# A change to a kernel

A Trainium2 kernel in raw Bass. Each change is traced through the code before it is run; then its result is given, and at the end why.

## The inputs

From the reference program:

~~~python
kernel_name = 'mk_metaformer_d4_conv_nchw256_r4_7619d2'
~~~

The reference program's inputs, by name, type and shape:

~~~text
x: float32 [16, 64, 24, 24]
L0_conv_w1: float32 [8, 64]
L0_conv_b1: float32 [8]
L0_conv_w2: float32 [64, 8]
L0_conv_b2: float32 [64]
L0_ffn_gate_w: float32 [64, 8]
L0_ffn_gate_b: float32 [8]
L0_ffn_W1: float32 [8, 64, 128]
L0_ffn_b1: float32 [8, 128]
L0_ffn_W2: float32 [8, 128, 64]
L0_ffn_b2: float32 [8, 64]
L1_conv_w1: float32 [8, 64]
L1_conv_b1: float32 [8]
L1_conv_w2: float32 [2, 128, 8]
L1_conv_b2: float32 [2, 128]
L1_ffn_Wr: float32 [64, 8]
L1_ffn_br: float32 [8]
L1_ffn_ln_g: float32 [8, 64]
L1_ffn_ln_b: float32 [8, 64]
L1_ffn_W1: float32 [8, 64, 256]
L1_ffn_b1: float32 [8, 256]
L1_ffn_W2: float32 [8, 256, 64]
L1_ffn_b2: float32 [8, 64]
L2_conv_w1: float32 [32, 64]
L2_conv_w2: float32 [64, 32]
L2_conv_w_enc: float32 [1, 64]
L2_conv_b_enc: float32 [1]
L2_ffn_router_w: float32 [8, 64]
L2_ffn_w1: float32 [8, 682, 64]
L2_ffn_w2: float32 [8, 64, 682]
L2_ffn_w3: float32 [8, 682, 64]
L3_conv_weight: float32 [64, 1, 3, 3]
L3_conv_bias: float32 [64]
L3_ffn_router_w: float32 [8, 64]
L3_ffn_w1: float32 [8, 682, 64]
L3_ffn_w2: float32 [8, 64, 682]
L3_ffn_w3: float32 [8, 682, 64]
~~~

## The kernel

This version passes the check below. Parts that the changes do not touch are left out, as marked.

~~~python
import numpy as np
import concourse.bass as bass
from concourse import mybir
from contextlib import ExitStack
FP32 = mybir.dt.float32
FP16 = mybir.dt.float16
I32 = mybir.dt.int32
ALU = mybir.AluOpType
ACT = mybir.ActivationFunctionType
AX = mybir.AxisListType
ds = bass.ds
B, C, HW = 16, 64, 24
# ... lines 13 to 23 left out
UNROLL = 4
JOIN = 3
TILES = -(-((TOPK * NTOK + E * (ROWS - 1)) // ROWS) // UNROLL) * UNROLL
# ... lines 27 to 85 left out
def program(nc, I, konst, out):
    ctx = ExitStack()
    with ctx:
        def sb(name, shape, dt=FP32):
            return ctx.enter_context(nc.sbuf_tensor(name, shape, dt))
        def sem(name):
            return ctx.enter_context(nc.semaphore(name))
# ... lines 93 to 164 left out
        names = ("const_ld small_ld zeroed rows_zero x_ld0 x_ld1 dve_chain consts_done xin_ps xin_done centred squared "
# ... lines 166 to 169 left out
                 "first_added xT_ps xT_done h_ps s_ready hp_ready y_grp y_done "
                 "stage_ld0 stage_ld1 stage_used wt_ps w_hi w_lo gelu_ready prod_ready hi_ready conv_done res_ps stored "
# ... lines 172 to 175 left out
        y_st = [sem(f"y_st{i}") for i in range(UNROLL)]
# ... lines 177 to 180 left out
            return 6 * (k + 1) if 0 <= k < 4 else 24 + 3 * (k - 3) if k >= 4 else 3 * (k + 1)
        SMALL = 16 * (2 * 20 + 3)
        NZERO = HALVES * -(-(TILES * ROWS // P * RW) // (NT * RW))
        G = [1, 1, 3, 3]
        order = [(l, h) for l in range(NL) for h in range(HALVES)]
        def n_of(l, h):
            return l * HALVES + h
        def group_base(l, h):
            return sum(G[a] * TILES for a, b in order[:n_of(l, h)])
        def tile_base(l, h):
            return n_of(l, h) * TILES
        LOOPS = TILES // UNROLL
        assert (LOOPS - 2) % JOIN == 0
        def experts(eng, h, i, tiles=range(-1, WORD - 1)):
            w = eng.value_load(eid[h][0:1, ds(i, 1)], min_val=0, max_val=E ** WORD - 1)
            return {k: eng.snap((w >> (3 * (k + 1))) & (E - 1), min_val=0, max_val=E - 1) for k in tiles}
        def middle(eng, body):
            with eng.Fori(0, (LOOPS - 2) // JOIN) as i:
                for j in range(JOIN):
                    body(i * JOIN + (j + 1))
        def split_base(l, h):
# ... lines 202 to 209 stand in the diff
            if s4 % 2 == 0:
                return [xn[:, 2 * (9 * m + t) + q, :] for t in range(4)] + [mx[:, 0, 2 * m + q, :]]
            return [mx[:, 1, 2 * m + q, :]] + [xn[:, 2 * (9 * m + 5 + t) + q, :] for t in range(4)]
        def pair(t, j):
            return t[:, 2 * j:2 * j + 2, :].rearrange("p q c -> p (q c)")
        def words(h):
            return rowsb[h][:, :, :].rearrange("p t c -> p (t c)").bitcast(I32)
        def gate_column(h):
            return words(h).bitcast(FP32).rearrange("p (t c) -> p t c", c=RW // 2)[:, :, RW // 2 - 1]
        def gain_view(v):
            m, k = divmod(v, 3)
            t0 = 9 * m + (0, 4, 5)[k]
            return t0, t0 + (4, 1, 4)[k]
        NV = 6
        GAIN_BANKS = [(6, 7), (0, 1), (2, 3), (4, 5)]
        def small_weights():
            small, later = [], []
            for q in range(2):
                cq, hq = slice(q * C, (q + 1) * C), slice(q * 8, (q + 1) * 8)
                small += [
                    (sc("c0w1")[cq, hq], I["L0_conv_w1"].rearrange("o c -> c o")),
# ... lines 231 to 255 left out
            return small, later
        @block.sync
        def _(sp):
            turn = Turn()
            sp.dma_start(K[:, :], konst).then_inc(s["const_ld"], 16)
            for h in range(HALVES):
                for q in range(2):
                    b0 = h * HB + q * QS
                    dst = (xn, tmp)[h][q * C:(q + 1) * C, :, :].rearrange("p t c -> p (t c)").rearrange(
                        "p (s n) -> p s n", s=QS)
                    sp.dma_start(dst, I["x"][b0:b0 + QS].rearrange("s c a b -> c s (a b)")).then_inc(s[f"x_ld{h}"], 16)
            for l in (0, 1):
                sp.dma_start(w2_in[l].rearrange("p (e k c) -> p e k c", e=E, c=C),
                             I[f"L{l}_ffn_W2"].rearrange("e (k p) c -> p e k c", p=P)).then_inc(s["b_ld"], 16)
                sp.dma_start(b2R[l][:, :], I[f"L{l}_ffn_b2"].rearrange("e c -> (e c)").partition_broadcast(P)
                             ).then_inc(s["b_ld"], 16)
            sp.dma_start(act[0][0:E, 0:P], I["L0_ffn_b1"]).then_inc(s["b_ld"], 16)
            sp.dma_start(act[1][0:2 * E, 0:P], I["L1_ffn_b1"].rearrange("e (k p) -> (e k) p", p=P)).then_inc(s["b_ld"], 16)
            for d in range(2):
                sp.dma_start(act[0][0:E, P + d * C:P + (d + 1) * C], I["L1_ffn_ln_g"]).then_inc(s["b_ld"], 16)
                sp.dma_start(act[1][0:E, P + d * C:P + (d + 1) * C], I["L1_ffn_ln_b"]).then_inc(s["b_ld"], 16)
            for l, w in ((0, H0), (1, H1)):
# ... lines 278 to 285 stand in the diff
                        sp.wait_ge(s["wt_ps"], (l - 2) * WT_BANKS + wt_after(k - 2))
                    if k < 4:
                        w = I[f"L{l}_ffn_{('w1', 'w3')[k // 2]}"][4 * (k % 2):4 * (k % 2 + 1)]
                        v = stage[k % 2][0:CH, :].rearrange("p (k e d c) -> p k e d c", k=NCH, e=4, d=2)
                        for c in range(NCH):
                            for d in range(2):
                                sp.dma_start(v[:, c, :, d, :], w[:, CH_AT[c]:CH_AT[c] + CH, :].rearrange("e p c -> p e c")
                                             ).then_inc(s[f"stage_ld{k % 2}"], 16)
                    else:
                        w = I[f"L{l}_ffn_w2"][4 * (k - 4):4 * (k - 3)]
                        sp.dma_start(stage[k % 2][0:C, 0:4 * H2].rearrange("p (e n) -> p e n", e=4),
                                     w.rearrange("e c n -> c e n")).then_inc(s[f"stage_ld{k % 2}"], 16)
# ... lines 298 to 310 stand in the diff
                    sp.wait_ge(s["y_done"], i * UNROLL + (tb + k + 1))
                    sp.dma_start(y_d[h][ds((i * UNROLL + k) * ROWS, ROWS), :].rearrange(
                        "(p s) c -> p (s c)", s=SUB), ysb[k][:, :]).then_inc(y_st[k], 16)
                sp.wait_ge(s["first_sent"], 16 * NT * (n + 1))
                sp.wait_ge(s["second_sent"], 16 * NT * (n + 1))
                for k in range(UNROLL):
                    load(0, 0, k)
                for k in range(ahead):
                    load(UNROLL, 0, k)
                def body(i, first=False, last=False):
                    for k in range(UNROLL):
                        if not (last and k + ahead >= UNROLL):
                            load(UNROLL + ahead, i, k)
                        if k > 0:
                            store(i, k - 1)
                        elif not first:
                            store(i - 1, UNROLL - 1)
                body(0, first=True)
                with sp.Fori(1, LOOPS - 2) as i:
                    body(i)
                body(LOOPS - 2, last=True)
                for k in range(UNROLL + 1):
# ... lines 333 to 341 stand in the diff
                    sp.wait_ge(s["t_done"], (NL * HALVES + HALVES + h + 1) * len(TB))
                    src = (xn, tmp)[h][q * C:(q + 1) * C, :, :].rearrange("p t c -> p (t c)").rearrange(
                        "p (s n) -> p s n", s=QS)
                    sp.dma_start(out[b0:b0 + QS].rearrange("s c a b -> c s (a b)"), src).then_inc(s["stored"], 16)
            sp.wait_ge(s["stored"], 16 * 2 * HALVES)
        @block.gpsimd
        def _(pool):
            pool.memset(S[:, :], 0.0).then_inc(s["zeroed"], 1)
            pool.memset(rowsb[0][:, :, :], 0.0).then_inc(s["rows_zero"], 1)
            pool.memset(onef[:, :], 1.0).then_inc(s["rows_zero"], 1)
            pool.wait_ge(s["rows_zero"], 2)
            for h in range(HALVES):
                pool.wait_ge(s[f"x_ld{h}"], 32)
            for h in range(HALVES):
                flat = rows_d[h].rearrange("(p r) c -> p (r c)", p=P)
                per = TILES * ROWS // P * (RW // 2)
                for a in range(0, per, NT * RW // 2):
                    w = min(NT * RW // 2, per - a)
                    pool.dma_start(flat[:, a:a + w], words(0)[:, 0:w]).then_inc(s["table_zero"], 16)
            pool.wait_ge(s["table_zero"], 16 * NZERO)
            def scatter(l, h):
                n = n_of(l, h)
# ... lines 364 to 373 left out
            def gather(l, h):
                n = n_of(l, h)
                for k in range(UNROLL):
                    pool.wait_ge(y_st[k], 16 * LOOPS * (n + 1))
# ... lines 378 to 391 left out
        def _(a):
# ... lines 393 to 434 left out
                    a.wait_ge(s["xn_ready"], 2 * NP * n_of(l, h) + NP + p + 1)
                    a.activation(rowsb[h][:, t0:t1, 0:C], xn[:, t0:t1, :], ACT.Copy).then_inc(s["split_hi"], 1)
                a.wait_ge(s["logit_shift"], turn(s["logit_shift"]))
                a.activation(ex[:, :], ex[:, :], ACT.Exp).then_inc(s["exp_ready"], 1)
            def wprep():
                for k in range(2):
                    for b in range(12):
                        a.wait_ge(s["wt_ps"], turn(s["wt_ps"]))
                        dst = (gA, uA)[k][:, b * 4 * CH:(b + 1) * 4 * CH]
                        a.activation(dst, PB[b % 4][:, 0:4 * CH], ACT.Copy, scale=WSCALE).then_inc(s["w_hi"], 1)
                for k in range(2):
                    for b in range(2):
                        a.wait_ge(s["wt_ps"], turn(s["wt_ps"]))
                        a.activation(dV[:, (2 * k + b) * 8:(2 * k + b + 1) * 8, 0, :], PB[4 + (3 * k + b) % 2][0:CH, :].rearrange(
                            "p (k c) -> p k c", c=C), ACT.Copy, scale=WSCALE).then_inc(s["w_hi"], 1)
                    turn(s["wt_ps"])
            def moe01(l, h):
                gb = group_base(l, h)
                chunks = l + 1
                def body(i):
                    es = experts(a, h, i, range(UNROLL))
# ... lines 456 to 463 stand in the diff
                            for dst in (hid[k % 2], hid_hl[k]):
                                ins = a.activation(dst[:, o], PB[k][:, o], ACT.Gelu, scale=1.0 / WSCALE, bias=b1)
                        ins.then_inc(s["gelu_ready"], 1)
                body(0)
                middle(a, body)
                body(LOOPS - 1)
            def moe23(l, h):
                gb, tb = group_base(l, h), tile_base(l, h)
                g0, sb_ = group_base(2, 0), split_base(l, h)
                def silu(i, k, g):
                    q = k * G[l] + g
                    w = i * (UNROLL * G[l]) + (gb + q)
                    a.wait_ge(s["h_ps"], w + 1)
                    if g < SPLIT:
                        a.wait_ge(s["hp_ready"], i * (UNROLL * SPLIT) + (g0 + sb_ + (k - 1) * SPLIT + g + 1))
                    else:
                        a.wait_ge(s["y_grp"], w + 1 - 2 * G[l])
                    a.activation(hold(k, g)[0:CH, :], PB[q % 2][0:CH, :], ACT.Silu, scale=1.0 / WSCALE
                                 ).then_inc(s["s_ready"], 1)
                def high(i, k, g):
                    w = i * (UNROLL * G[l]) + (gb + k * G[l] + g)
                    a.wait_ge(s["prod_ready"], w + 1 - g0)
                    a.wait_ge(s["y_grp"], w + 1 - G[l])
                    a.activation(hl[g][0:CH, 0:2 * ROWS], hold(k, g)[0:CH, :], ACT.Copy).then_inc(s["hi_ready"], 1)
                def take(i, k, t):
                    r = (k + t) % UNROLL
                    a.wait_ge(s["xT_ps"], i * UNROLL + (tb + k + t + 1))
                    a.wait_ge(s["y_done"], i * UNROLL + (tb + k + t - UNROLL + 1))
                    gv = xs[r][:, :].bitcast(FP32).rearrange("p (s c) -> p s c", s=SUB)[:, :, RW // 2 - 1]
                    a.activation(gt[r][:, :], gv, ACT.Copy, scale=1.0 / WSCALE ** 2)
                    a.activation(xT[r][:, :], PB[6 + r % 2][:, :].bitcast(FP16)[:, 0:ROWS], ACT.Copy
                                 ).then_inc(s["xT_done"], 1)
# ... lines 496 to 502 left out
                                take(i, k, 2)
                take(0, 0, 0)
                take(0, 1, 0)
                body(0)
                middle(a, body)
                body(LOOPS - 1, last=True)
            def first_weights():
                for l, w in ((0, H0), (1, H1)):
                    if l == 0:
                        a.wait_ge(s["stage_ld0"], 32)
                    else:
                        a.wait_ge(s["w01_done"], 1)
                    a.activation(wA[l][:, :], stage[l][:, 0:E * w], ACT.Copy, scale=WSCALE).then_inc(s["w_hi"], 1)
                a.wait_ge(s["b_ld"], 16 * 10)
                for l in (0, 1):
                    a.activation(wD[l][:, :].rearrange("p (k s c) -> p k s c", s=2, c=C)[:, :, 0, :],
                                 w2_in[l].rearrange("p (k c) -> p k c", c=C), ACT.Copy, scale=WSCALE).then_inc(s["w_hi"], 1)
            a.wait_ge(s["zeroed"], 1)
            for dst, src in small_weights()[0]:
                a.dma_start(dst, src, allow_slow_non_contiguous=True).then_inc(s["small_ld"], 16)
            for l in range(NL):
                for h in range(HALVES):
# ... lines 525 to 534 stand in the diff
            def link(ins):
                ins.then_inc(s["dve_chain"], 1)
                v.wait_ge(s["dve_chain"], turn(s["dve_chain"]))
            def bc(ap, m):
                return ap.unsqueeze(2).broadcast_to([ap.shape[0], ap.shape[1], m])
            def bt(ap, m):
                return ap.unsqueeze(1).broadcast_to([ap.shape[0], m, ap.shape[1]])
            def ln(xh, eps, added=None):
                for p, (t0, t1) in enumerate(PARTS):
                    if added is not None:
                        v.wait_ge(second_added[p], 16 * (t1 - t0) * (added + 1))
                    link(v.tensor_reduce(st[:, 0, t0:t1], xh[:, t0:t1, :], AX.X, ALU.add))
                    link(v.tensor_scalar(st[:, 1, t0:t1], st[:, 0, t0:t1], 1.0 / C, None, ALU.mult))
                    v.tensor_tensor(xn[:, t0:t1, :], xh[:, t0:t1, :], bc(st[:, 1, t0:t1], C), ALU.subtract
                                    ).then_inc(s["centred"], 1)
                for t0, t1 in PARTS:
                    v.wait_ge(s["squared"], turn(s["squared"]))
                    ins = v.tensor_reduce(st[:, 0, t0:t1], tmp[:, t0:t1, :], AX.X, ALU.add)
                link(ins)
                v.tensor_scalar(st[:, 2, :], st[:, 0, :], 1.0 / C, eps, ALU.mult, ALU.add).then_inc(s["var_ready"], 1)
                v.wait_ge(s["std_ready"], turn(s["std_ready"]))
                link(v.reciprocal(st[:, 4, :], st[:, 3, :]))
# ... lines 557 to 771 left out
            def wprep():
                for k in range(2):
                    for b in range(12):
                        v.wait_ge(s["w_hi"], turn(s["w_hi"]))
                        hi = (gA, uA)[k][:, b * 4 * CH:(b + 1) * 4 * CH]
                        lo = (gB, uB)[k][:, b * 4 * CH:(b + 1) * 4 * CH]
                        v.scalar_tensor_tensor(lo, PB[b % 4][:, 0:4 * CH], WSCALE, hi, ALU.mult, ALU.subtract
                                               ).then_inc(s["w_lo"], 1)
                for k in range(2):
                    for b in range(2):
                        v.wait_ge(s["w_hi"], turn(s["w_hi"]))
                        at = slice((2 * k + b) * 8, (2 * k + b + 1) * 8)
                        v.scalar_tensor_tensor(dV[:, at, 1, :], PB[4 + (3 * k + b) % 2][0:CH, :].rearrange(
                            "p (k c) -> p k c", c=C), WSCALE, dV[:, at, 0, :], ALU.mult, ALU.subtract).then_inc(s["w_lo"], 1)
                    v.wait_ge(s["wt_ps"], turn(s["wt_ps"], 27 if k == 0 else 3))
                    v.tensor_scalar(dF[:, k * 512:(k + 1) * 512], PB[4 + (3 * k + 2) % 2][0:CH, :], WSCALE, None, ALU.mult
                                    ).then_inc(s["w_lo"], 1)
                v.wait_ge(s["w_lo"], turn(s["w_lo"], 30))
                last = dF[0:OVERLAP, :].rearrange("p (e k c) -> p e k c", e=E, k=NFU)[:, :, NFU - 1, :]
                v.memset(last, 0.0).then_inc(s["w_lo"], 1)
                turn(s["w_lo"])
            def moe(l, h):
                n, tb, gb = n_of(l, h), tile_base(l, h), group_base(l, h)
# ... lines 795 to 802 stand in the diff
                        ins = v.tensor_tensor(y, src, bt(b2R[l][:, ds(e * C, C)], SUB), ALU.add)
                    else:
                        src = PB[4 + k % 2][:, 0:SUB * 2 * C].rearrange("p (u s c) -> p u c s", u=SUB, s=2)
                        ins = v.tensor_reduce(y, src, AX.X, ALU.add)
                    ins.then_inc(s["b_done"], 1)
                    v.wait_ge(s["b_done"], t + 4)
                    v.tensor_tensor(ysb[k][:, :].rearrange("p (u c) -> p u c", u=SUB), y, bc(gt[k][:, :], C), ALU.mult
                                    ).then_inc(s["y_done"], 1)
                def take(i, k, t):
                    r = (k + t) % UNROLL
# ... lines 813 to 819 stand in the diff
                    v.wait_ge(s["gelu_ready"], i * UNROLL + (gb + k + 1))
                    w = (l + 1) * ROWS
                    p = hid_hl[k]
                    v.tensor_tensor(p[:, 2 * ROWS:2 * ROWS + w], hid[k % 2][:, 0:w], p[:, 0:w], ALU.subtract
                                    ).then_inc(s["hp_ready"], 1)
                def body01(i, last=False, first=False):
                    es = experts(v, h, i, range(0 if first else -1, UNROLL if last else UNROLL - 1))
                    for k in range(UNROLL):
                        split(i, k)
                        if k > 0:
                            evict(i, k - 1, es[k - 1])
                        elif not first:
                            evict(i - 1, UNROLL - 1, es[-1])
                        if not (last and k + AHEAD >= UNROLL):
                            take(i, k, AHEAD)
                    if last:
                        evict(i, UNROLL - 1, es[UNROLL - 1])
                g0, sb_ = group_base(2, 0), split_base(l, h)
                def product(i, k, g):
                    q = k * G[l] + g
                    p = hold(k, g)[0:CH, :]
                    v.wait_ge(s["s_ready"], i * (UNROLL * G[l]) + (gb + q + 1 - g0))
                    v.tensor_tensor(p, PB[2 + q % 2][0:CH, :], p, ALU.mult).then_inc(s["prod_ready"], 1)
                def low(i, k, g):
                    v.wait_ge(s["hi_ready"], i * (UNROLL * SPLIT) + (sb_ + k * SPLIT + g + 1))
                    v.tensor_tensor(hl[g][0:CH, 2 * ROWS:4 * ROWS], hold(k, g)[0:CH, :], hl[g][0:CH, 0:2 * ROWS], ALU.subtract
                                    ).then_inc(s["hp_ready"], 1)
# ... lines 847 to 856 left out
                if l < 2:
# ... lines 858 to 861 left out
                    body01(LOOPS - 1, last=True)
                else:
                    body23(0, first=True)
                    middle(v, body23)
                    body23(LOOPS - 1)
                    evict(LOOPS - 1, UNROLL - 2)
                    evict(LOOPS - 1, UNROLL - 1)
# ... lines 869 to 885 left out
                    v.wait_ge(s["w_hi"], turn(s["w_hi"]))
                    wv = wD[l][:, :].rearrange("p (k s c) -> p k s c", s=2, c=C)
                    v.scalar_tensor_tensor(wv[:, :, 1, :], w2_in[l].rearrange("p (k c) -> p k c", c=C), WSCALE, wv[:, :, 0, :],
                                           ALU.mult, ALU.subtract).then_inc(s["stage_used"], 1)
                    v.tensor_scalar(b2R[l][:, :], b2R[l][:, :], WSCALE, None, ALU.mult)
                v.wait_ge(s["small_ld"], SMALL)
                v.tensor_scalar(wencb[:, :], kc("blk"), sc("c2we"), None, ALU.mult).then_inc(s["b_done"], 1)
            v.wait_ge(s["const_ld"], 16)
            v.tensor_copy(id16[:, :], ident)
            v.tensor_copy(tri16[:, :], kc("tri"))
            v.memset(one16[:, :], 1.0)
            v.tensor_scalar(i15[:, :], kc("i2"), 1.5, None, ALU.mult).then_inc(s["consts_done"], 1)
            for h in range(HALVES):
                for b, (j0, j1) in enumerate(TB):
                    v.wait_ge(s["xin_ps"], turn(s["xin_ps"]))
                    xv = x[h][:, 2 * j0:2 * j1, :].rearrange("p t c -> p (t c)")
                    v.tensor_copy(xv, PB[b][:, 0:(j1 - j0) * P]).then_inc(s["xin_done"], 1)
            v.wait_ge(s["xin_done"], turn(s["xin_done"], HALVES * len(TB)))
            v.wait_ge(s["rows_zero"], 2)
            v.wait_ge(s["consts_done"], 1)
            for l in range(NL):
                for h in range(HALVES):
# ... lines 908 to 917 stand in the diff
        @block.tensor
        def _(pe):
            turn = Turn()
            def wait_part(n, norm, j):
                for p, (t0, _) in enumerate(PARTS):
                    if 2 * j == t0:
                        pe.wait_ge(s["xn_ready"], NP * (2 * n + norm) + p + 1)
            def transposes(src, sem_ps, n=None, norm=0, last=None):
                for b, (j0, j1) in enumerate(TB):
                    if n is not None:
                        wait_part(n, norm, j0)
                    for p, (t0, t1) in enumerate(PARTS):
                        if last is not None and 2 * j0 == t0:
                            pe.wait_ge(second_added[p], 16 * (t1 - t0) * (last + 1))
                    for j in range(j0, j1):
                        ins = pe.transpose(PB[b][:, (j - j0) * P:(j - j0 + 1) * P], src(j), ident)
                    ins.then_inc(sem_ps, 1)
            def conv0(n):
                pe.wait_ge(s["mixed_ready"], turn(s["mixed_ready"]))
                for smp in range(HB):
                    ops = pieces(*divmod(smp, QS))
# ... lines 939 to 941 left out
                for smp in range(HB):
                    q, s4 = divmod(smp, QS)
                    ops = pieces(q, s4)
# ... lines 945 to 1025 left out
                transposes(lambda j: flat[:, j * P:(j + 1) * P], s["res_ps"])
            def route(l, h):
                pe.wait_ge(s["applied"], n_of(l, h) + 1)
                transposes(lambda j: pair(xn, j), s["t_ps"], n_of(l, h), 1)
                flat = tmp[:, :, :].rearrange("p t c -> p (t c)")
                for b, (j0, j1) in enumerate(TB):
                    pe.wait_ge(s["t_done"], turn(s["t_done"]))
                    for j in range(j0, j1):
                        ins = pe.matmul(PB[5][:, j * 16:(j + 1) * 16], flat[:, j * P:(j + 1) * P], sc(f"r{l}"),
                                        start=True, stop=True)
                ins.then_inc(s["logits_ps"], 1)
                pe.wait_ge(s["onehot_ready"], turn(s["onehot_ready"]))
                pe.matmul(PB[6][:, 0:E * NT], tri16[:, :], mt[:, :], start=True, stop=True)
                pe.matmul(PB[7][:, 0:E * NT], one16[:, :], mt[:, :], start=True, stop=True).then_inc(s["rank_ps"], 1)
            def prep(l, h):
                n = n_of(l, h)
                if n > 0:
                    pe.wait_ge(s["route_ready"], n)
                if l == 0:
                    pe.wait_ge(s["xn_ready"], NP * (2 * n + 1))
                (conv0, conv1, conv2, conv3)[l](n)
                route(l, h)
# ... lines 1048 to 1053 stand in the diff
                    vv = stage[k % 2][0:CH, :].rearrange("p (k e m) -> p e k m", k=NCH, e=4)
                    for b in range(6):
                        n = 6 * k + b
                        if n >= 4:
                            pe.wait_ge(s["w_lo"], lo + n - 3)
                        for i in range(4):
                            e, c = divmod(4 * b + i, NCH)
                            ins = pe.matmul(PB[n % 4][:, i * CH:(i + 1) * CH], vv[:, e, c, :], ident[0:CH, 0:CH],
                                            start=True, stop=True)
                        ins.then_inc(s["wt_ps"], 1)
                for k in range(2):
                    stage_n[k] += 1
                    pe.wait_ge(s[f"stage_ld{k}"], 16 * stage_n[k])
                    for b in range(3):
                        n = 3 * k + b
                        if n >= 2:
                            pe.wait_ge(s["w_lo"], lo + 24 + n - 1)
                        for i in range(8):
                            e, c = divmod(8 * b + i, NSP) if b < 2 else (i // NFU, NSP + i % NFU)
                            src = stage[k][0:C, e * H2 + CH_AT[c]:e * H2 + CH_AT[c] + CH]
                            ins = pe.transpose(PB[4 + n % 2][0:CH, i * C:(i + 1) * C], src, ident[0:C, 0:C])
                        ins.then_inc(s["wt_ps"], 1)
                turn(s["w_lo"], 31)
                pe.wait_ge(s["w_lo"], lo + 31)
            def moe(l, h):
                n, tb, gb = n_of(l, h), tile_base(l, h), group_base(l, h)
                g_ = G[l]
                g0 = group_base(2, 0)
                width = (H0, H1)[l] if l < 2 else 0
                def turn_rows(i, k, t):
# ... lines 1084 to 1090 stand in the diff
                    ins.then_inc(s["xT_ps"], 1)
                def up01(i, k, t, e):
                    r = (k + t) % UNROLL
                    pe.wait_ge(s["xT_done"], i * UNROLL + (tb + k + t + 1))
                    for c in range(l + 1):
                        o = slice(c * ROWS, (c + 1) * ROWS)
                        at = ds(e * width + c * P, P)
                        pe.matmul(PB[r][:, o], wA[l][:, at], xT[r][:, :], start=True, stop=False)
                        ins = pe.matmul(PB[r][:, o], wB[l][:, at], xT[r][:, :], start=False, stop=True)
                    ins.then_inc(s["h_ps"], 1)
                def down01(i, k, e):
                    pe.wait_ge(s["hp_ready"], i * UNROLL + (gb + k + 1))
                    y = PB[4 + k % 2]
                    for c in range(l + 1):
                        at = (e * (l + 1) + c) * (2 * C)
                        high, low = wD[l][:, ds(at, C)], wD[l][:, ds(at + C, C)]
                        for part, w in ((0, low), (0, high), (2 * ROWS, high)):
                            for u in range(SUB):
                                col = part + c * ROWS + u * P
                                ins = pe.matmul(y[:, u * C:(u + 1) * C], hid_hl[k][:, col:col + P], w,
                                                start=(c == 0 and u == 0 and w is low), stop=(c == l and part > 0),
                                                skip_group_check=True)
                    ins.then_inc(s["y_grp"], 1)
                def body01(i, last=False):
                    es = experts(pe, h, i, range(UNROLL if last else UNROLL + 2))
                    for k in range(UNROLL):
                        if not (last and k + AHEAD >= UNROLL):
                            turn_rows(i, k, AHEAD)
                        if not (last and k + 2 >= UNROLL):
                            up01(i, k, 2, es[k + 2])
                        down01(i, k, es[k])
                def up23(i, k, g, e):
# ... lines 1123 to 1129 stand in the diff
                            at = ds(e * (NCH * CH) + (2 * g + c) * CH, CH)
                            pe.matmul(PB[bank][0:CH, o], w[0][:, at], xT[k][:, :], start=True, stop=False)
                            ins = pe.matmul(PB[bank][0:CH, o], w[1][:, at], xT[k][:, :], start=False, stop=True)
                    ins.then_inc(s["h_ps"], 1)
                def down23(i, k, g, e):
                    if g < SPLIT:
                        pe.wait_ge(s["hp_ready"], i * (UNROLL * SPLIT) + (g0 + split_base(l, h) + k * SPLIT + g + 1))
                    else:
                        pe.wait_ge(s["prod_ready"], i * (UNROLL * g_) + (gb + k * g_ + g + 1 - g0))
                    y = PB[4 + k % 2]
                    for c in range(2):
                        if g < SPLIT:
                            w = dW[:, ds(e * (NSP * 2 * C) + (2 * g + c) * 2 * C, 2 * C)]
                        else:
                            w = dF[:, ds(e * (NFU * C) + (2 * (g - SPLIT) + c) * C, C)]
                        for u in range(SUB):
                            col = c * ROWS + u * P
                            o = u * 2 * C
                            if g < SPLIT:
                                pe.matmul(y[:, o:o + 2 * C], hl[g][0:CH, col:col + P], w,
                                          start=(g == 0 and c == 0 and u == 0), stop=False, skip_group_check=True)
                                ins = pe.matmul(y[:, o:o + C], hl[g][0:CH, 2 * ROWS + col:2 * ROWS + col + P],
# ... lines 1152 to 1155 left out
                    ins.then_inc(s["y_grp"], 1)
                def body23(i, first=False, last=False):
                    es = experts(pe, h, i, range(0 if first else -1, UNROLL))
                    for k in range(UNROLL):
                        if not (last and k + 2 >= UNROLL):
                            turn_rows(i, k, 2)
                        for g in range(g_):
# ... lines 1163 to 1167 left out
                    if last:
                        for g in range(g_):
                            down23(i, UNROLL - 1, g, es[UNROLL - 1])
                pe.wait_ge(s["route_ready"], 2 * (l + 1))
                if l < 2:
# ... lines 1173 to 1179 left out
                    body01(LOOPS - 1, last=True)
                else:
# ... lines 1182 to 1185 left out
                    body23(LOOPS - 1, last=True)
# ... lines 1187 to 1192 left out
                pe.transpose(PB[5][:, 128 + E:128 + 2 * E], act[1][0:E, P:2 * P], ident[0:E, 0:E]).then_inc(s["b_ps"], 1)
                pe.wait_ge(s["b_done"], 1)
                pe.wait_ge(s["stage_ld1"], 32)
                for e in range(E):
                    for c in range(2):
                        at = e * H1 + c * P
                        ins = pe.matmul(PB[6][:, 2 * e + c:2 * e + c + 1], stage[1][0:C, at:at + P], lnT[0:C, E + e:E + e + 1],
                                        start=True, stop=True)
                ins.then_inc(s["l1b_ps"], 1)
            pe.wait_ge(s["const_ld"], 16)
            for h in range(HALVES):
                pe.wait_ge(s[f"x_ld{h}"], 32)
                src = (xn, tmp)[h][:, :, :].rearrange("p t c -> p (t c)")
                for b, (j0, j1) in enumerate(TB):
                    if h:
                        pe.wait_ge(s["xin_done"], b + 1)
                    for j in range(j0, j1):
                        ins = pe.transpose(PB[b][:, (j - j0) * P:(j - j0 + 1) * P], src[:, j * P:(j + 1) * P], ident)
                    ins.then_inc(s["xin_ps"], 1)
            for l in range(NL):
                for h in range(HALVES):
# ... lines 1214 to 1223 stand in the diff
                    pe.wait_ge(s["t_done"], turn(s["t_done"], len(TB)))
                transposes(lambda j: pair(x[h], j), s["t_ps"], last=n_of(NL - 1, h))
_NAMES = ["x"] + [f"L0_conv_{n}" for n in ("w1", "b1", "w2", "b2")] + \
    [f"L0_ffn_{n}" for n in ("gate_w", "gate_b", "W1", "b1", "W2", "b2")] + \
    [f"L1_conv_{n}" for n in ("w1", "b1", "w2", "b2")] + \
    [f"L1_ffn_{n}" for n in ("Wr", "br", "ln_g", "ln_b", "W1", "b1", "W2", "b2")] + \
    [f"L2_conv_{n}" for n in ("w1", "w2", "w_enc", "b_enc")] + [f"L2_ffn_{n}" for n in ("router_w", "w1", "w2", "w3")] + \
    ["L3_conv_weight", "L3_conv_bias"] + [f"L3_ffn_{n}" for n in ("router_w", "w1", "w2", "w3")]
def kernel(**inputs):
    import concourse.bacc as bacc
    from concourse.bass_utils import run_bass_kernel_spmd
    nc = bacc.Bacc("TRN2", target_bir_lowering=False, num_devices=1)
    arrays, aps = {}, {}
    for name in _NAMES:
        arr = np.ascontiguousarray(inputs[name])
        arrays[f"in_{name}"] = arr
        aps[name] = nc.dram_tensor(f"in_{name}", arr.shape, mybir.dt.from_np(arr.dtype), kind="ExternalInput").ap()
    k = constants()
    arrays["konst"] = k
    konst = nc.dram_tensor("konst", k.shape, FP32, kind="ExternalInput").ap()
    out = nc.dram_tensor("out", (B, C, HW, HW), FP32, kind="ExternalOutput").ap()
# ... lines 1245 to 1247 left out
~~~

## The check

Each version is built for the chip and then run in the instruction-level simulator with its race detector on. The run must end, and the outputs must be finite and agree with the reference within bounds. A version can fail by a data race, a semaphore race, a deadlock, NaN or inf, wrong values, a read of memory that it has not written, or a refusal by the build. The simulator fills memory that was never written with NaN and refuses most reads of bytes that still belong to an earlier tile.

## Change 1, to the kernel above

~~~diff
--- before.py
+++ after.py
@@ -202,8 +202,8 @@
             return (n_of(l, h) - n_of(2, 0)) * TILES * SPLIT
         def hold(k, g):
             return prod[g if g < SPLIT else SPLIT + k % 2]
-        def wait_from(eng, semaphore, value, floor):
-            if not isinstance(value, int) or value > floor:
+        def wait_from(eng, semaphore, value):
+            if not isinstance(value, int) or value > 0:
                 eng.wait_ge(semaphore, value)
         def pieces(q, s4):
             m = s4 // 2
@@ -278,8 +278,8 @@
                 for d in range(2):
                     sp.dma_start(stage[l][d * C:(d + 1) * C, 0:E * w].rearrange("p (e n) -> p e n", e=E),
                                  I[f"L{l}_ffn_W1"].rearrange("e d n -> d e n")).then_inc(s[f"stage_ld{l}"], 16)
-            def load_stage(l):
-                for k in range(6):
+            def load_stage(l, pieces):
+                for k in pieces:
                     if l == 2 and k < 2:
                         sp.wait_ge(s["stage_used"], 2)
                     else:
@@ -298,13 +298,13 @@
             sp.wait_ge(s["zeroed"], 1)
             for dst, src in small_weights()[1]:
                 sp.dma_start(dst, src, allow_slow_non_contiguous=True).then_inc(s["small_ld"], 16)
-            load_stage(2)
+            load_stage(2, range(2))
             def moe(l, h):
                 n, tb = n_of(l, h), tile_base(l, h)
                 ahead = AHEAD if l < 2 else 2
                 def load(t, i, k):
                     r = (k + t) % UNROLL
-                    wait_from(sp, s["xT_done"], i * UNROLL + (tb + k + t - UNROLL + 1), 0)
+                    wait_from(sp, s["xT_done"], i * UNROLL + (tb + k + t - UNROLL + 1))
                     sp.dma_start(xs[r][:, :].bitcast(I32), rows_d[h][ds((i * UNROLL + (k + t)) * ROWS, ROWS), :].rearrange(
                         "(p s) c -> p (s c)", s=SUB)).then_inc(xs_ld[r], 16)
                 def store(i, k):
@@ -333,9 +333,12 @@
                     store(*divmod((LOOPS - 1) * UNROLL - 1 + k, UNROLL))
             for l in range(NL):
                 if l == 3:
-                    load_stage(3)
+                    load_stage(3, range(2, 6))
                 for h in range(HALVES):
                     moe(l, h)
+                if l == 0:
+                    load_stage(2, range(2, 6))
+                    load_stage(3, range(2))
             for h in range(HALVES):
                 for q in range(2):
                     b0 = h * HB + q * QS
@@ -456,8 +459,8 @@
                     for k in range(UNROLL):
                         v = i * UNROLL + (gb + k)
                         a.wait_ge(s["h_ps"], v + 1)
-                        wait_from(a, s["hp_ready"], v - 1, 0)
-                        wait_from(a, s["y_grp"], v - 3, 0)
+                        wait_from(a, s["hp_ready"], v - 1)
+                        wait_from(a, s["y_grp"], v - 3)
                         for c in range(chunks):
                             o = slice(c * ROWS, (c + 1) * ROWS)
                             b1 = b1T[l][:, ds(es[k] * chunks + c, 1)]
@@ -525,10 +528,12 @@
                     prep(l, h)
                     if l == 0 and h == 0:
                         first_weights()
-                if l in (0, 3):
+                if l == 3:
                     wprep()
                 for h in range(HALVES):
                     (moe01 if l < 2 else moe23)(l, h)
+                if l == 0:
+                    wprep()
         @block.vector
         def _(v):
             turn = Turn()
@@ -795,8 +800,8 @@
                 def evict(i, k, e=None):
                     t = i * UNROLL + (tb + k)
                     v.wait_ge(s["y_grp"], i * (UNROLL * G[l]) + (gb + (k + 1) * G[l]))
-                    wait_from(v, y_st[k], i * 16 + 16 * LOOPS * n, 0)
-                    wait_from(v, s["y_done"], t - 1, 0)
+                    wait_from(v, y_st[k], i * 16 + 16 * LOOPS * n)
+                    wait_from(v, s["y_done"], t - 1)
                     y = yb[k % 2][:, :].rearrange("p (u c) -> p u c", u=SUB)
                     if l < 2:
                         src = PB[4 + k % 2][:, 0:SUB * C].rearrange("p (u c) -> p u c", u=SUB)
@@ -813,7 +818,7 @@
                     v.wait_ge(s["xT_ps"], i * UNROLL + (tb + k + t + 1))
                     gv = xs[r][:, :].bitcast(FP32).rearrange("p (s c) -> p s c", s=SUB)[:, :, RW // 2 - 1]
                     if t == UNROLL - 1:
-                        wait_from(v, s["y_done"], i * UNROLL + (tb + k), 0)
+                        wait_from(v, s["y_done"], i * UNROLL + (tb + k))
                     v.tensor_scalar(gt[r][:, :], gv, 1.0 / WSCALE, None, ALU.mult)
                     v.tensor_copy(xT[r][:, :], PB[6 + r % 2][:, :].bitcast(FP16)[:, 0:ROWS]).then_inc(s["xT_done"], 1)
                 def split(i, k):
@@ -908,10 +913,12 @@
                     prep(l, h)
                     if l == 0 and h == 0:
                         first_weights()
-                if l in (0, 3):
+                if l == 3:
                     wprep()
                 for h in range(HALVES):
                     moe(l, h)
+                if l == 0:
+                    wprep()
             for h in range(HALVES):
                 flat = (xn, tmp)[h][:, :, :].rearrange("p t c -> p (t c)")
                 tr_out(flat)
@@ -1048,6 +1055,7 @@
             stage_n = [2, 2]
             def wprep(l):
                 lo = turn(s["w_lo"], 0)
+                pe.wait_ge(s["y_done"], tile_base(1, 0) if l == 0 else tile_base(l, 0))
                 for k in range(4):
                     stage_n[k % 2] += 2 * NCH
                     pe.wait_ge(s[f"stage_ld{k % 2}"], 16 * stage_n[k % 2])
@@ -1084,7 +1092,7 @@
                     r = (k + t) % UNROLL
                     pe.wait_ge(xs_ld[r], i * 16 + 16 * (LOOPS * n + 1 + (k + t) // UNROLL))
                     if t == 0 or (l >= 2 and isinstance(i, int)):
-                        wait_from(pe, s["xT_done"], i * UNROLL + (tb + k + t - 1), 0)
+                        wait_from(pe, s["xT_done"], i * UNROLL + (tb + k + t - 1))
                     bank = PB[6 + r % 2][:, :].bitcast(FP16)
                     for u in range(SUB):
                         ins = pe.transpose(bank[:, u * P:(u + 1) * P], xs[r][:, u * RW:u * RW + P], id16[:, :])
@@ -1123,7 +1131,7 @@
                     q = k * g_ + g
                     if g == 0:
                         pe.wait_ge(s["xT_done"], i * UNROLL + (tb + k + 1))
-                    wait_from(pe, s["prod_ready"], i * (UNROLL * g_) + (gb + q - 1 - group_base(2, 0)), 0)
+                    wait_from(pe, s["prod_ready"], i * (UNROLL * g_) + (gb + q - 1 - group_base(2, 0)))
                     for c in range(2):
                         for w, bank in (((gA, gB), q % 2), ((uA, uB), 2 + q % 2)):
                             o = slice(c * ROWS, (c + 1) * ROWS)
@@ -1214,10 +1222,12 @@
                     prep(l, h)
                     if l == 0 and h == 0:
                         first_weights()
-                if l in (0, 3):
+                if l == 3:
                     wprep(l)
                 for h in range(HALVES):
                     moe(l, h)
+                if l == 0:
+                    wprep(l)
             pe.wait_ge(s["y_done"], tile_base(NL, 0))
             for h in range(HALVES):
                 if h:
~~~

### Trace

1. The diff, in order.
 - `wait_from` loses its `floor` argument and compares with 0; the sp, ACT, DVE and PE call sites lose their trailing `0`.
 - `load_stage(l)` becomes `load_stage(l, pieces)`. It touches `stage[0]`, `stage[1]`, `stage_ld0/1`, and waits on `stage_used` and `wt_ps`.
 - sp issues layer 2 pieces 0-1 early. After the layer 0 `moe` calls it issues layer 2 pieces 2-5 and layer 3 pieces 0-1. At l == 3 it issues layer 3 pieces 2-5.
 - ACT, DVE and PE move the first `wprep` from before the layer 0 `moe` calls to after them. It touches PB[0..5], `gA,uA,gB,uB,dV,dF`, `wt_ps`, `w_hi`, `w_lo`.
 - PE `wprep` gains a wait on `y_done`.

2. `wait_from`. Every former call printed passed `floor` 0, so `value > floor` and `value > 0` agree, and a runtime `value` always waits in both. All the printed calls, the definition included, now carry three arguments. The parameter name `pieces` hides the nested function `pieces(q, s4)` only inside `load_stage`, which does not call it. The behaviour is identical.

3. sp waits, by number. `wt_after(k)` gives 6(k+1) for k in 0..3, 24+3(k-3) from 4 on, and 3(k+1) below 0.
 - Layer 2, k=0,1: `stage_used` >= 2, unchanged.
 - Layer 2, k=2..5: `wt_after(0..3)` = 6, 12, 18, 24.
 - PE `wprep` increments `wt_ps` 6 times for each of four pieces, then 3 times for each of two, which is 30 in all. `WT_BANKS` is defined in a left-out line; the DVE `turn(s["wt_ps"], 27 if k == 0 else 3)` also totals 30.
 - Layer 3, k=0: 30 + `wt_after(-2)` = 30-3 = 27, the end of layer 2's piece 4, the last reader of `stage[0]`.
 - Layer 3, k=1: 30+0 = 30, the end of piece 5, the last reader of `stage[1]`.
 - Layer 3, k=2..5: 36, 42, 48, 54.
 Each overwrite gated by `wt_ps` waits on the increment attached to the last matmul or transpose that reads the old piece.

4. Can `stage_ld` be met by the wrong DMA? PE begins with `stage_n = [2, 2]`. On the first `wprep` it waits for 16(2+2·NCH), then 16(2+4·NCH), then 16(3+4·NCH) on each semaphore. The next increments on `stage_ld0`, from layer 3 piece 0, come only after `wt_ps` reached 27, and PE passed the 16(3+4·NCH) wait before producing increments 25 to 27. For `stage_ld1` the gate is 30, likewise after its wait. Layer 2 piece 2 waits for `wt_ps` 6, after PE's wait on piece 0. Only one piece per semaphore is ever outstanding, so a full count means all its DMAs have landed. No semaphore race is found here.

5. Does sp now block something PE needs? sp order is: pieces 0-1, `moe(0,0)`, `moe(0,1)`, pieces 2-5, layer 3 pieces 0-1, `moe(1,0)`. Its `moe(0,1)` ends with the last store, after `y_done` reaches 2·TILES. sp then waits for `wt_ps` 6, which comes from PE `wprep`. PE gets there after issuing `moe(0,1)`, and needs `y_done` >= `tile_base(1,0)` = 2·TILES plus pieces 0-1, already issued. DVE delivers 2·TILES from `moe(0,1)`'s last `evict`, which comes before its own `wprep`. Those evictions wait on `y_st` stores that sp issued earlier. Then ACT, DVE and PE all stand in `wprep`, and sp feeds the pieces. No cycle. At l == 3, sp issues pieces 2-5 against PE `wprep(3)`, whose pieces 0-1 landed long before; its `y_done` threshold `tile_base(3,0)` = 6·TILES is met by layers 0 to 2.

6. Queue order of `turn` counts. In each engine `first_weights` still precedes the first `wprep`, and `wprep(3)` still follows it, so the sequences of `turn(w_hi)`, `turn(wt_ps)` and `turn(w_lo)` in the printed code are unchanged. `gelu_ready`, `hp_ready`, `y_grp` and `y_done` in `moe` use `group_base`/`tile_base`, independent of where `wprep` lies. `b_done` in `evict` waits on `t + 4`, and `wprep` never increments it.

7. PSUM at the new place. Layer 0 `moe` wrote PB[0..3] (hidden), PB[4..5] (y), PB[6..7] (row transposes). Could ACT still be reading PB[3] in a Gelu when PE writes PB[3] for `n` = 3, where no `w_lo` wait exists (`if n >= 4`)? The chain for the last tile is Gelu -> `gelu_ready` -> DVE `split` -> `hp_ready` -> PE `down01` -> `y_grp` -> DVE `evict` -> `b_done` -> `y_done`. The new `pe.wait_ge(s["y_done"], tile_base(1, 0) if l == 0 else tile_base(l, 0))` needs all 2·TILES, so every Gelu and every read of PB[4]/PB[5] is complete. This matters because the PSUM page of the Trainium skill says that two engines in one bank and quadrant collide, with no arbitration. PB[6..7] are not used by `wprep`.

8. Leaving `wprep`. PE ends with `pe.wait_ge(s["w_lo"], lo + 31)`. The DVE memset that gives increment 31 follows a wait for 30, and each DVE subtraction waited for the ACT copy of the same bank through `w_hi`. So PB[0..5] are free before `prep(1, 0)` writes them. PE additionally waits there on `route_ready` >= 2, which `moe(0)` already required.

9. SBUF destinations. `gA,uA,gB,uB,dV,dF` are first read on PE in layer 2 by `up23` and `down23`, after PE's `w_lo` wait, so each is written before PE's first read. In the former order they stayed live across both layers' `moe01` calls, so they cannot share bytes with what those calls write. In the new order they are written later, after `first_weights` finished with `w2_in`.

10. What of `stage` lifetimes? Pieces 0-1 of layer 2 now stay through `moe(0, *)`; those of layer 3 stay through layers 1 and 2. If `hid`, `hl` or `prod` shared bytes with `stage`, the old order would allow it and the new one would not. The allocations stand in left-out lines and no printed line makes such a view. The printed `stage` users are `first_weights`, `load_stage` and `wprep` only. This stays open as a residual risk, not a finding.

11. Removal of `wprep` before `moe(0, 0)`: its waits no longer separate `prep(0,1)` from `moe(0,0)`. PE then goes from `route(0,1)`, which wrote PB[0..7], into `moe` directly. Line `pe.wait_ge(s["route_ready"], 2 * (l + 1))` requires 2 before any `moe` work in layer 0, just as layers 1 and 2 enter `moe` without a `wprep` between. That needs the router's PSUM readers of half 1 to precede `route_ready`; the same transition occurs at layer 1 with identical code for that wait. Weights: `up01` reads `wA`, `wB`, and `wB` and `wD` come from DVE `first_weights`. Is there still an order to PE? DVE's `first_weights` precedes DVE's `prep(0,1)` on its in-order queue, and that half's `route_ready` is needed by PE. The DVE `b2R` scaling is read by DVE much later. ACT's `b1T` is in left-out code. The printed gates hold.

12. Weighing: the riskiest new access is PE `wprep` writing PB[0..5] just after layer 0, closed by the `y_done` wait at 2·TILES. Next is the early refill of `stage`, closed by `wt_ps` 27 and 30. What remains is unseen aliasing of `stage`, or a completion edge once given by the moved `wprep`. The forecast is that the version passes.

Verdict before the run: it passes the check (chance of passing: 77 in 100).

### Result

The version passed the check.

## Why change 1 passed

A near version deadlocked:

~~~text
DeadlockException: Deadlock detected!
simulate(): machine quiescent with 19 timeline(s) still parked — deadlock:
  Core 0: PE waits for SP, SP waits for PE.
  The program has branches, so an instruction said to be still to come may never run.
  Core 0: PE is stuck at I-17094 (
~~~

From that version to this one:

~~~diff
--- before.py
+++ after.py
@@ -279,6 +279,6 @@
                     sp.dma_start(stage[l][d * C:(d + 1) * C, 0:E * w].rearrange("p (e n) -> p e n", e=E),
                                  I[f"L{l}_ffn_W1"].rearrange("e d n -> d e n")).then_inc(s[f"stage_ld{l}"], 16)
-            def load_stage(l):
-                for k in range(6):
+            def load_stage(l, pieces):
+                for k in pieces:
                     if l == 2 and k < 2:
                         sp.wait_ge(s["stage_used"], 2)
@@ -299,5 +299,5 @@
             for dst, src in small_weights()[1]:
                 sp.dma_start(dst, src, allow_slow_non_contiguous=True).then_inc(s["small_ld"], 16)
-            load_stage(2)
+            load_stage(2, range(2))
             def moe(l, h):
                 n, tb = n_of(l, h), tile_base(l, h)
@@ -334,7 +334,10 @@
             for l in range(NL):
                 if l == 3:
-                    load_stage(3)
+                    load_stage(3, range(2, 6))
                 for h in range(HALVES):
                     moe(l, h)
+                if l == 0:
+                    load_stage(2, range(2, 6))
+                    load_stage(3, range(2))
             for h in range(HALVES):
                 for q in range(2):
~~~

The easiest place to break this change is the order of the sp queue. `wprep` is what raises `wt_ps`, and it now follows `moe(0, 0)` and `moe(0, 1)` on PE. Those calls need the row loads that sp issues, through `pe.wait_ge(xs_ld[r], ...)`.

The near version kept `for k in range(6):` and a plain `load_stage(2)` ahead of sp's first `moe`. Pieces 0 and 1 wait only on `stage_used`. Piece 2 waits on `wt_ps` >= (2-2)·`WT_BANKS` + `wt_after(0)` = 6, which PE can give only after layer 0. sp therefore never reaches the first row load, and PE never reaches `wprep`. The message fits this: "PE waits for SP, SP waits for PE". It is cut before it names PE's semaphore; that wait is likely the `xs_ld` one.

In the kernel before the change, `wprep` ran before layer 0's `moe`, so the six-piece load could finish.

Here `load_stage(2, range(2))` stops before any `wt_ps` wait, and `load_stage(2, range(2, 6))` follows layer 0's `moe` on sp, as `wprep` does on PE. Layer 3 pieces 0-1 wait for 27 and 30, which the same `wprep` supplies.

The rule comes from the code and the message: a wait in an in-order queue must not precede work that its own increment depends on.

On a chip. No chip run of this version is shown, and a pass in the simulator leaves that open.

The trace in hindsight. The forecast was right. Step 5 decided it: it set sp's new order against PE's and found that `wprep` is reached after sp has served `moe(0,1)`. Steps 3 and 4 support it with the thresholds 6, 12, 18, 24, then 27 and 30, and the `stage_ld` counts; these recount correctly, with 30 taken for the unprinted `WT_BANKS`. These two sentences are not exact, without harm to the forecast. Step 10 says that the printed `stage` users are `first_weights`, `load_stage` and `wprep` only, but sp's opening W1 loads, printed ahead of `load_stage`, also write `stage[0]` and `stage[1]`. Step 11 says that `wD` comes from DVE `first_weights`, but ACT writes its high halves (`wv` index 0 of the `s` axis); DVE waits on `w_hi` before it writes the low ones. Step 10 rested on left-out allocations and step 11 partly on left-out router and `b1T` code. The run settles, for the simulator, that neither unseen aliasing of `stage` nor a lost completion edge made it fail.

To carry over. When a step that releases staging buffers is moved later on one engine, walk the loader's queue and check that no wait on that release comes before loads which the moved step's predecessors need.
